# A change to a kernel

A Trainium2 kernel in raw Bass. Each change is traced through the code before it is run; then its result is given, and at the end why.

## The inputs

The reference program's inputs, by name, type and shape:

~~~text
x: float32 [16, 512, 128]
adj: float32 [16, 512, 512]
L0_gnn_w_se: float32 [3, 128]
L0_gnn_b_se: float32 [3]
L0_gnn_conv1_w: float32 [128, 128, 1]
L0_gnn_bn1_g: float32 [128]
L0_gnn_bn1_b: float32 [128]
L0_gnn_bn1_m: float32 [128]
L0_gnn_bn1_v: float32 [128]
L0_gnn_conv2_w: float32 [128, 128, 17]
L0_gnn_bn2_g: float32 [128]
L0_gnn_bn2_b: float32 [128]
L0_gnn_bn2_m: float32 [128]
L0_gnn_bn2_v: float32 [128]
L0_gnn_w_msg: float32 [128, 128]
L0_gnn_b_msg: float32 [128]
L0_gnn_w_ih: float32 [384, 256]
L0_gnn_b_ih: float32 [384]
L0_gnn_w_hh: float32 [384, 128]
L0_gnn_b_hh: float32 [384]
L1_gnn_W: float32 [128, 128]
L1_gnn_bW: float32 [128]
L1_gnn_wai: float32 [1, 128]
L1_gnn_bai: float32 [1]
L1_gnn_waj: float32 [1, 128]
L1_gnn_baj: float32 [1]
~~~

## The kernel

This version passes the check below. Parts that the changes do not touch are left out, as marked.

~~~python
import concourse.bass as bass
from concourse import mybir
from contextlib import ExitStack
F32 = mybir.dt.float32
F32R = mybir.dt.float32r
ALU = mybir.AluOpType
ACT = mybir.ActivationFunctionType
class Turn:
    def __init__(self, parity, before, prev, now, loaded, stored, layer0=True, layer1=True,
                 final=True, first0=False, first1=False):
        self.parity = parity
        self.now = now
        self.prev = prev
        self.before = before
        self.loaded = loaded
        self.stored = stored
        self.layer0, self.layer1, self.final = layer0, layer1, final
        self.first0 = first0
        self.first1 = first1
def resnorm_kernel(nc, x, adj, w_se, b_se, conv1_w, bn1_g, bn1_b, bn1_m, bn1_v, conv2_w, bn2_g,
                   bn2_b, bn2_m, bn2_v, w_msg, b_msg, w_ih, b_ih, w_hh, b_hh, W, bW, wai, bai,
                   waj, baj, out):
    G, N, D = x.shape
    P = 128
    C = N // P
    TAPS = conv2_w.shape[2]
    PAD = TAPS // 2
    SE = w_se.shape[0]
    AUG = D + 4
    KU = 4 * SE + 4
    VOFF = 32
    EPS = 1e-5
    ALPHA = 0.2
    SINK = -1e9
    MASKED = -9e15 / ALPHA
    ctx = ExitStack()
    with ctx:
        def sb(name, shape, dt=F32):
            return ctx.enter_context(nc.sbuf_tensor(name, shape, dt))
        def sem(name):
            return ctx.enter_context(nc.semaphore(name))
        ctx.enter_context(nc.allow_non_contiguous_dma("parameter vectors as columns, once"))
        ident = sb("ident", [P, P])
        half_power = sb("half_power", [P, C])
        raw_conv1 = sb("raw_conv1", [P, D])
        raw_conv2 = sb("raw_conv2", [P, D * TAPS])
        EVEN, ODD = TAPS // 2 + 1, TAPS // 2
        raw_sums = sb("raw_sums", [P, ODD, D])
        raw_msg = sb("raw_msg", [P, D])
        raw_se = sb("raw_se", [SE, D])
        raw_ih = sb("raw_ih", [P, 3, 2 * D])
        raw_hh = sb("raw_hh", [P, 3, D])
        raw_W = sb("raw_W", [P, D])
        NW = 1 + ODD + TAPS + 9
        wh = sb("wh", [P, NW, D], F32R)
        wl = sb("wl", [P, NW, D], F32R)
        CONV1, CONV_SUM, CONV2 = 0, 1, 1 + ODD
        IH_CONV, IH_MSG, HH = CONV2 + TAPS, CONV2 + TAPS + 3, CONV2 + TAPS + 6
# ... lines 59 to 72 left out
        att_w = sb("att_w", [P, 2])
# ... lines 74 to 76 left out
        adj_in = sb("adj_in", [P, C, N])
        xT = sb("xT", [P, 2, N])
        xh, xl = sb("xh", [P, N], F32R), sb("xl", [P, N], F32R)
        HALF = N // 2
        HW = HALF + PAD
# ... lines 82 to 84 left out
        x_shared = sb("x_shared", [P, N])
        msg_raw = sb("msg_raw", [P, C, AUG])
        msg = sb("msg", [P, C, D])
        s_sq = sb("s_sq", [P, C, SE])
        sq_a, sq_b = sb("sq_a", [P, C, 1]), sb("sq_b", [P, C, 1])
        uv = sb("uv", [P, C, VOFF + KU])
        U, V = sb("U", [KU, N], F32R), sb("V", [KU, N], F32R)
        E = sb("E", [P, 2, N])
        AT = sb("AT", [P, C, N])
        conv_sum = sb("conv_sum", [P, N])
        xc = sb("xc", [P, N])
        xch, xcl = sb("xch", [P, N], F32R), sb("xcl", [P, N], F32R)
# ... lines 97 to 103 left out
        x1 = sb("x1", [P, 2, C, D])
        x1h, x1l = sb("x1h", [P, N], F32R), sb("x1l", [P, N], F32R)
        z = sb("z", [P, C, AUG])
        AJ, AI = D, D + 1
        no_edge = sb("no_edge", [P, C, N])
        ajm = sb("ajm", [P, C, N])
        amax, u_max, leaky_max = sb("amax", [P, C]), sb("u_max", [P, C]), sb("leaky_max", [P, C])
        neg_max, sink_in, sink = sb("neg_max", [P, C]), sb("sink_in", [P, C]), sb("sink", [P, C])
        ai_small = sb("ai_small", [P, C])
        e_small = sb("e_small", [P, C, N])
        e = sb("e", [P, C, N])
        p = sb("p", [P, C, N])
        row_sum, den, rden = sb("row_sum", [P, C]), sb("den", [P, C]), sb("rden", [P, C])
        pT = sb("pT", [P, C, N])
        oT = sb("oT", [P, N])
        y2 = sb("y2", [P, C, D])
        stats2, mv2 = sb("stats2", [P, C, 6]), sb("mv2", [P, C, 2])
        var_eps2, rstd2 = sb("var_eps2", [P, C]), sb("rstd2", [P, C])
        out_sb = sb("out_sb", [P, C, D])
        bank = [ctx.enter_context(nc.psum_tensor(f"bank{k}", [P, N], F32)) for k in range(8)]
        B_CONV = B_R = bank[0]
        B_Z, B_IN, B_HN = bank[1], bank[2], bank[3]
        B_A, B_B = bank[4], bank[5]
        B_C, B_D = bank[6], bank[7]
        def chunk(ap, c, width=P):
            return ap[:, c * width:(c + 1) * width]
        def pair(b):
            return b[:, 0:2 * AUG].rearrange("p (c f) -> p c f", c=2)
        params_loaded, weights_loaded = sem("params_loaded"), sem("weights_loaded")
# ... lines 133 to 137 left out
        x_loaded, adj_loaded, out_free = sem("x_loaded"), sem("adj_loaded"), sem("out_free")
        s = {n: sem(n) for n in (
            "xT_mm xT_done xh_done xl_done conv1_mm h1_done h_diff_done hho_done hlo_done hhd_done hld_done "
            "msg_mm0 msg_mm1 msg_raw0 msg_raw1 msg_done "
            "uv_sh uv_sl uv_squares uv_sum1 uv_sum uv_sqh uv_sql uv_done uv_mm U_done V_done "
            "dist_mm0 dist_mm1 dist_mm2 dist_mm3 adjT_mm0 adjT_mm1 adjT_mm2 adjT_mm3 "
            "E_done0 E_done1 E_done2 E_done3 AT_done0 AT_done1 AT_done2 AT_done3 "
            "no_edge_done shared_mm x_shared_done conv2_mm conv_sum_done xc_done xch_done xcl_done nmp_mm xnh_done xnl_done "
            "hn_mm xgates_mm conv_gates_mm gates_mm ghb_done tr_done tz_done q1_done q2_done "
            "nn_done x_part_done n_part_done y_done "
            "yT_mm stats_done mv_done var_done rstd_done x1_done x1T_mm x1h_done x1l_done "
            "z_mm0 z_mm1 z_done0 z_done1 ajb_mm ai_small_done "
            "ajm_done0 ajm_done1 ajm_done2 ajm_done3 u_max_done leaky_max_done neg_max_done "
            "sink_in_done sink_done e_small0 e_small1 e_small2 e_small3 e_done0 e_done1 e_done2 "
            "e_done3 p_done0 p_done1 p_done2 p_done3 pT_mm0 pT_mm1 pT_mm2 pT_mm3 "
            "pT_done0 pT_done1 pT_done2 pT_done3 att_mm oT_done o_mm den_done rden_done "
            "y2_done stats2_done mv2_done var2_done rstd2_done out_done").split()}
        x_dram = x.rearrange("g (c p) d -> g p c d", p=P)
        adj_dram = adj.rearrange("g (c p) m -> g p c m", p=P)
        out_dram = out.rearrange("g (c p) d -> g p c d", p=P)
        def column(v):
            return v.rearrange("(p a) -> p a", a=1)
        def row_everywhere(v):
            return v.rearrange("(a n) -> a n", a=1).to_broadcast([P, v.shape[0]])
        def run_turns(eng, turn):
            turn(Turn(0, None, None, 1, 16, None, layer1=False, final=False, first0=True))
            turn(Turn(1, None, 1, 2, 32, None, final=False, first1=True))
            regs = {}
            for name in ("gm1", "g0", "g1", "g2", "s0", "s1", "s2", "s3"):
                regs[name] = eng.alloc_register(name)
            with eng.Fori(2, G, 2) as g:
                for k, name in enumerate(("gm1", "g0", "g1", "g2")):
                    eng.reg_add(regs[name], g, k - 1)
                for k in range(4):
                    eng.reg_mul(regs[f"s{k}"], regs[("gm1", "g0", "g1", "g2")[k]], 16)
                v = {name: eng.snap(r, min_val=1) for name, r in regs.items()}
                turn(Turn(0, v["gm1"], v["g0"], v["g1"], v["s2"], v["s0"]))
                turn(Turn(1, v["g0"], v["g1"], v["g2"], v["s3"], v["s1"]))
            turn(Turn(G % 2, G - 1, G, None, None, 16 * (G - 1), layer0=False))
            turn(Turn((G + 1) % 2, G, None, None, None, 16 * G, layer0=False, layer1=False))
        block = ctx.enter_context(nc.Block())
        @block.sync
        def _(sp):
            sp.dma_start(x_in[:], x_dram[0]).then_inc(x_loaded, 16)
            sp.dma_start(raw_conv1[:], conv1_w.rearrange("o i k -> o (i k)")).then_inc(weights_loaded, 16)
            sp.dma_start(raw_conv2[:], conv2_w.rearrange("o i k -> o (i k)")).then_inc(weights_loaded, 16)
            sp.dma_start(raw_msg[:], w_msg).then_inc(weights_loaded, 16)
            sp.dma_start(raw_se[:], w_se).then_inc(weights_loaded, 16)
            sp.dma_start(raw_ih[:], w_ih.rearrange("(a o) i -> o a i", a=3)).then_inc(weights_loaded, 16)
            sp.dma_start(raw_hh[:], w_hh.rearrange("(a o) i -> o a i", a=3)).then_inc(weights_loaded, 16)
            sp.dma_start(raw_W[:], W).then_inc(weights_loaded, 16)
            sp.dma_start(adj_in[:], adj_dram[0]).then_inc(adj_loaded, 16)
            def load_x(g, here):
                sp.wait_ge(s["xT_mm"], here)
                sp.dma_start(x_in[:], x_dram[g]).then_inc(x_loaded, 16)
            def load_adj(g, here):
                sp.wait_ge(s["adjT_mm3"], here)
                sp.wait_ge(s["no_edge_done"], here)
                sp.dma_start(adj_in[:], adj_dram[g]).then_inc(adj_loaded, 16)
            def store(g, here):
                sp.wait_ge(s["out_done"], here)
                sp.dma_start(out_dram[g], out_sb[:]).then_inc(out_free, 16)
            for g in range(2):
                load_x(g + 1, g + 1)
                load_adj(g + 1, g + 1)
            with sp.Fori(2, G - 1) as g:
                load_x(g + 1, g + 1)
                load_adj(g + 1, g + 1)
                store(g - 2, g - 1)
            store(G - 3, G - 2)
            store(G - 2, G - 1)
            store(G - 1, G)
            sp.wait_ge(out_free, 16 * (G + 1))
        @block.gpsimd
        def _(pool):
# ... lines 213 to 222 left out
            pool.wait_ge(constants_ready, 5)
            pool.memset(uv[:, :, 4 * SE + 2:KU], 1.0).then_inc(constants_ready, 1)
            pool.memset(uv[:, :, VOFF + 4 * SE:VOFF + 4 * SE + 2], -1.0).then_inc(constants_ready, 1)
            pool.wait_ge(weights_loaded, 7 * 16)
            taps = raw_conv2[:].rearrange("p (i k) -> p k i", k=TAPS)
            pool.tensor_tensor(raw_sums[:], taps[:, 0:2 * ODD:2, :], taps[:, 1:2 * ODD:2, :],
                               ALU.add).then_inc(taps_summed, 1)
            pool.wait_ge(setup_dve, 1)
            pool.tensor_tensor(bn_scale[:], bn_tmp[:], half_power[:, 0:2], ALU.pow).then_inc(setup_pow, 1)
            def turn(t):
# ... lines 233 to 243 left out
                    def u_view(a):
                        return uv[:, :, 2 * SE * a:2 * SE * (a + 1)].rearrange("p c (b k) -> p c b k", b=2)
                    def v_view(a):
                        return uv[:, :, VOFF:VOFF + 4 * SE].rearrange("p c (b a k) -> p c b a k", b=2, a=2)[:, :, :, a, :]
                    sv = msg_raw[:, :, D:D + SE]
                    def twice(ap):
                        return ap.rearrange("p c (b k) -> p c b k", b=1).to_broadcast([P, C, 2, SE])
# ... lines 251 to 278 left out
                    pool.tensor_scalar(uv[:, :, VOFF + 4 * SE + 2:VOFF + KU],
                                       uv[:, :, 4 * SE:4 * SE + 2], -1.0, None,
                                       ALU.mult).then_inc(s["uv_done"], 1)
                if t.layer1:
                    pool.wait_ge(s["var_done"], t.prev)
                    pool.tensor_tensor(rstd[:], var_eps[:], half_power[:], ALU.pow).then_inc(s["rstd_done"], 1)
                if t.final:
                    pool.wait_ge(s["var2_done"], t.before)
                    pool.tensor_tensor(rstd2[:], var_eps2[:], half_power[:], ALU.pow).then_inc(s["rstd2_done"], 1)
            run_turns(pool, turn)
        @block.scalar
        def _(act):
            for k, v in enumerate((bn1_g, bn1_b, bn1_m, bn1_v, bn2_g, bn2_b, bn2_m, bn2_v)):
# ... lines 292 to 302 left out
            def turn(t):
                par = t.parity
                def exp_dist(c):
                    act.wait_ge(s[f"dist_mm{c}"], t.now)
                    if c >= 2:
                        act.wait_ge(s[f"AT_done{c - 2}"], t.now)
                    elif not t.first0:
                        act.wait_ge(s[f"AT_done{c + 2}"], t.prev)
                    act.activation(E[:, c % 2, :], B_A[:], ACT.Exp).then_inc(s[f"E_done{c}"], 1)
                def p_out(c):
                    act.wait_ge(s[f"pT_mm{c}"], t.before)
                    act.activation(pT[:, :, c * P:(c + 1) * P], B_D[:].rearrange("p (m n) -> p m n", m=C),
                                   ACT.Copy).then_inc(s[f"pT_done{c}"], 1)
                if t.layer1:
                    act.wait_ge(s["hn_mm"], t.prev)
                    act.wait_ge(params_ready, 1)
# ... lines 319 to 331 left out
                if t.layer1:
# ... lines 333 to 336 left out
                    if not t.first1:
                        act.wait_ge(s["n_part_done"], t.before)
                    act.activation(tz[:], B_Z[:], ACT.Tanh, bias=gru_half[:, 1:2], scale=0.5).then_inc(s["tz_done"], 1)
                if t.final:
                    p_out(0)
                if t.layer0:
                    act.wait_ge(s["conv1_mm"], t.now)
                    act.wait_ge(params_ready, 1)
                    if t.first0:
# ... lines 346 to 356 left out
                    act.activation(hh[:, 0, PAD // 2:PAD // 2 + HALF], h1[:, 3:3 + N:2],
                                   ACT.Copy).then_inc(s["hho_done"], 1)
                if t.final:
                    p_out(2)
                if t.layer1:
                    act.wait_ge(s["q2_done"], t.prev)
                    if not t.first1:
                        act.wait_ge(s["n_part_done"], t.before)
                    act.activation(nn[:], q2[:], ACT.Tanh, bias=gru_bi[:, 2:3]).then_inc(s["nn_done"], 1)
                if t.layer0:
                    act.wait_ge(s["h_diff_done"], t.now)
                    if not t.first0:
                        act.wait_ge(s["conv2_mm"], t.prev)
                        act.wait_ge(s["hld_done"], t.prev)
                    act.activation(hh[:, 1:3, :], h_diff[:], ACT.Copy).then_inc(s["hhd_done"], 1)
                if t.layer0:
                    act.wait_ge(s["msg_raw1"], t.now)
                    if not t.first0:
                        act.wait_ge(s["nmp_mm"], t.prev)
                    act.activation(msg[:], msg_raw[:, :, 0:D], ACT.Relu).then_inc(s["msg_done"], 1)
                if t.final:
                    act.wait_ge(s["att_mm"], t.before)
                    act.activation(oT[:], B_D[:], ACT.Copy).then_inc(s["oT_done"], 1)
                if t.layer0:
                    act.wait_ge(s["uv_mm"], t.now)
# ... lines 382 to 384 left out
                if t.layer1:
                    act.wait_ge(s["x1T_mm"], t.prev)
                    if not t.first1:
                        act.wait_ge(s["z_mm1"], t.before)
                    act.activation(x1h[:], B_C[:], ACT.Copy).then_inc(s["x1h_done"], 1)
                if t.layer0:
                    exp_dist(0)
                    exp_dist(1)
                    exp_dist(2)
                    exp_dist(3)
                if t.layer1:
                    for c in range(C):
                        act.wait_ge(s[f"ajm_done{c}"], t.prev)
                        if c == 0:
                            act.wait_ge(s["ai_small_done"], t.prev)
                        if not t.first1:
                            act.wait_ge(s[f"e_done{c}"], t.before)
                        act.activation(e_small[:, c, :], ajm[:, c, :], ACT.Identity, bias=ai_small[:, c:c + 1],
                                       scale=ALPHA).then_inc(s[f"e_small{c}"], 1)
                if t.layer0:
                    act.wait_ge(s["conv_sum_done"], t.now)
                    if not t.first0:
                        act.wait_ge(s["xcl_done"], t.prev)
                    act.activation(xc[:], conv_sum[:], ACT.Relu, bias=bn_shift[:, 1:2]).then_inc(s["xc_done"], 1)
                if t.layer1:
                    act.wait_ge(s["sink_in_done"], t.prev)
                    if not t.first1:
                        act.wait_ge(s["den_done"], t.before)
                    act.activation(sink[:], sink_in[:], ACT.Exp).then_inc(s["sink_done"], 1)
                    for c in range(C):
                        act.wait_ge(s[f"e_done{c}"], t.prev)
                        if not t.first1:
                            act.wait_ge(s[f"pT_mm{c}"], t.before)
                            if c == 0:
                                act.wait_ge(s["den_done"], t.before)
                        act.activation(p[:, c, :], e[:, c, :], ACT.Exp, bias=neg_max[:, c:c + 1],
                                       accum_out=row_sum[:, c:c + 1]).then_inc(s[f"p_done{c}"], 1)
                        if t.layer0 and c == 1:
                            act.wait_ge(s["nmp_mm"], t.now)
                            if not t.first0:
                                act.wait_ge(s["gates_mm"], t.prev)
# ... lines 426 to 432 left out
        def _(dve):
# ... lines 434 to 473 left out
            def by_parity(ap):
                return ap.rearrange("p (i e) -> p e i", e=2)
            def bias_pair(b):
                return b[:].rearrange("p (c f) -> p c f", c=1).to_broadcast([P, 2, AUG])
            def turn(t):
                par = t.parity
                def mask_AT(c):
                    dve.wait_ge(s[f"E_done{c}"], t.now)
                    dve.wait_ge(s[f"adjT_mm{c}"], t.now)
                    if not t.first0:
                        dve.wait_ge(s["nmp_mm"], t.prev)
                    dve.tensor_tensor(AT[:, c, :], E[:, c % 2, :], (B_B, B_IN)[c % 2][:],
                                      ALU.mult).then_inc(s[f"AT_done{c}"], 1)
                def p_out(c):
                    dve.wait_ge(s[f"pT_mm{c}"], t.before)
                    dve.tensor_copy(pT[:, :, c * P:(c + 1) * P],
                                    B_C[:].rearrange("p (m n) -> p m n", m=C)).then_inc(s[f"pT_done{c}"], 1)
                if t.layer0:
                    dve.wait_ge(s["xh_done"], t.now)
                    dve.wait_ge(s["xT_done"], t.now)
# ... lines 494 to 504 left out
                    dve.tensor_tensor(den[:], row_sum[:], sink[:], ALU.add).then_inc(s["den_done"], 1)
# ... lines 506 to 514 left out
                if t.layer1:
                    dve.wait_ge(s["q1_done"], t.prev)
                    if not t.first1:
                        dve.wait_ge(s["nn_done"], t.before)
                    dve.tensor_tensor(q2[:], q1[:], B_IN[:], ALU.add).then_inc(s["q2_done"], 1)
                if t.final:
                    p_out(1)
                if t.layer1:
                    dve.wait_ge(s["tz_done"], t.prev)
                    if not t.first1:
# ... lines 525 to 527 left out
                if t.layer0:
# ... lines 529 to 532 left out
                    dve.tensor_tensor(hl[:, 0, body], h1[:, 3:3 + N:2], hh[:, 0, body].bitcast(F32),
                                      ALU.subtract).then_inc(s["hlo_done"], 1)
                if t.final:
                    p_out(3)
                if t.layer1:
                    dve.wait_ge(s["nn_done"], t.prev)
                    dve.wait_ge(s["tz_done"], t.prev)
# ... lines 540 to 602 left out
                if t.layer1:
                    for k, b in enumerate((B_C, B_D)):
                        dve.wait_ge(s[f"z_mm{k}"], t.prev)
                        if not t.first1:
                            dve.wait_ge(s["att_mm"], t.before)
                            dve.wait_ge(s["e_done3"], t.before)
                            dve.wait_ge(s["u_max_done"], t.before)
                        dve.tensor_tensor(z[:, 2 * k:2 * k + 2, :], pair(b), bias_pair(z_bias),
                                          ALU.add).then_inc(s[f"z_done{k}"], 1)
                    dve.wait_ge(s["z_done1"], t.prev)
                    if not t.first1:
                        dve.wait_ge(s["e_small3"], t.before)
                    dve.tensor_scalar(ai_small[:], z[:, :, AI], ALPHA, None, ALU.mult).then_inc(s["ai_small_done"], 1)
# ... lines 616 to 647 left out
                if t.layer1:
# ... lines 649 to 659 left out
                    if not t.first1:
                        dve.wait_ge(s["sink_done"], t.before)
                    dve.tensor_scalar(sink_in[:], neg_max[:], SINK, None, ALU.add).then_inc(s["sink_in_done"], 1)
                def leaky(c):
                    dve.wait_ge(s[f"e_small{c}"], t.prev)
                    if not t.first1:
                        dve.wait_ge(s[f"p_done{c}"], t.before)
                    dve.scalar_tensor_tensor(out=e[:, c, :], in0=ajm[:, c, :], scalar=z[:, c, AI:AI + 1],
                                             in1=e_small[:, c, :], op0=ALU.add,
                                             op1=ALU.max).then_inc(s[f"e_done{c}"], 1)
                if t.layer1:
                    leaky(0)
# ... lines 672 to 684 left out
                if t.layer0:
                    dve.wait_ge(s["xnh_done"], t.now)
                    if not t.first0:
                        dve.wait_ge(s["gates_mm"], t.prev)
                    dve.tensor_tensor(xnl[:], B_A[:], xnh[:].bitcast(F32), ALU.subtract).then_inc(s["xnl_done"], 1)
                if t.layer0:
                    dve.wait_ge(adj_loaded, t.loaded)
                    if t.layer1:
                        dve.wait_ge(s["ajm_done3"], t.prev)
                    dve.tensor_scalar(no_edge[:], adj_in[:], 0.0, MASKED, ALU.is_le,
                                      ALU.mult).then_inc(s["no_edge_done"], 1)
            def layer_norm_stats(when, src, ready, stats, mv, var_eps, tag, eps):
                dve.wait_ge(s[ready], when)
                for c in range(C):
                    last = dve.bn_stats(stats[:, c, :], src[:, c * P:(c + 1) * P])
                last.then_inc(s[f"stats{tag}_done"], 1)
                dve.wait_ge(constants_ready, 1)
                dve.wait_ge(s[f"stats{tag}_done"], when)
                for c in range(C):
                    last = dve.bn_aggr(mv[:, c, :], stats[:, c, :])
                last.then_inc(s[f"mv{tag}_done"], 1)
                dve.wait_ge(s[f"mv{tag}_done"], when)
                dve.tensor_scalar(var_eps[:], mv[:, :, 1], eps, None, ALU.add).then_inc(s[f"var{tag}_done"], 1)
            run_turns(dve, turn)
        @block.tensor
        def _(pe):
            def three(out, w, r, start, stop):
                pe.matmul(out, w[0], r[0], start=start, stop=False)
                pe.matmul(out, w[0], r[1], start=False, stop=False)
                return pe.matmul(out, w[1], r[0], start=False, stop=stop)
            def weight(k):
                return wh[:, k, :], wl[:, k, :]
            conv2_by_tap = raw_conv2[:].rearrange("p (i k) -> p i k", k=TAPS)
            raws = [raw_conv1[:]] + [raw_sums[:, a, :] for a in range(ODD)] + [conv2_by_tap[:, :, k] for k in range(TAPS)] \
                + [raw_ih[:, a, 0:D] for a in range(3)] + [raw_ih[:, a, D:2 * D] for a in range(3)] \
                + [raw_hh[:, a, :] for a in range(3)]
            pe.wait_ge(constants_ready, 1)
            pe.wait_ge(weights_loaded, 7 * 16)
            pe.wait_ge(params_loaded, 18 * 16)
            pe.transpose(B_C[:, 0:D], raw_msg[:], ident[:])
            pe.transpose(B_C[:, D:D + SE], raw_se[:], ident[0:SE, 0:SE])
            pe.transpose(B_C[:, 256:256 + D], raw_W[:], ident[:])
            pe.matmul(B_C[:, 256 + D:256 + D + 2], raw_W[:], att_w[:], start=True, stop=True)
            pe.matmul(B_D[:, 0:2], bW_col[:].to_broadcast([P, P]), att_w[:], start=True,
                      stop=True).then_inc(att_folded, 1)
            pe.wait_ge(taps_summed, 1)
            for k, raw in enumerate(raws):
# ... lines 732 to 738 left out
            CONVS = 3 * EVEN - 1
            X, XC, XN = (xh, xl), (xch, xcl), (xnh, xnl)
            def full(pr):
                return pr[0][:], pr[1][:]
            def turn(t):
                par = t.parity
                def conv2(first, end):
                    for k in range(first, end):
                        a, part = k % EVEN, k // EVEN
                        if k == EVEN:
                            pe.wait_ge(s["hld_done"], t.now)
                        w = ((CONV_SUM + a if a < ODD else CONV2 + TAPS - 1), CONV2 + 2 * a, CONV2 + 2 * a + 1)[part]
                        last = three((B_Z[:, 0:HALF], B_CONV[:, 0:HALF], B_CONV[:, HALF:N])[part], weight(w),
                                     (hh[:, part, a:a + HALF], hl[:, part, a:a + HALF]),
                                     a == 0, a == (EVEN, EVEN, ODD)[part] - 1)
                        if k == EVEN - 1:
                            last.then_inc(s["shared_mm"], 1)
                    if end == CONVS:
                        last.then_inc(s["conv2_mm"], 1)
# ... lines 758 to 775 left out
                def p_turn(c):
                    b = B_D if c % 2 == 0 else B_C
                    pe.wait_ge(s[f"p_done{c}"], t.before)
                    if c >= 2:
                        pe.wait_ge(s[f"pT_done{c - 2}"], t.before)
                    for m in range(C):
                        last = pe.transpose(chunk(b, m), p[:, c, m * P:(m + 1) * P], ident[:])
                    last.then_inc(s[f"pT_mm{c}"], 1)
                if t.layer0:
                    pe.wait_ge(x_loaded, t.loaded)
# ... lines 786 to 823 left out
                if t.layer1:
                    pe.wait_ge(s["y_done"], t.prev)
                    if t.final:
                        pe.wait_ge(s["pT_done3"], t.before)
                    for c in range(C):
                        last = pe.transpose(chunk(B_C, c), y[:, c * P:(c + 1) * P], ident[:])
                    last.then_inc(s["yT_mm"], 1)
                if t.final:
                    pe.wait_ge(s["pT_done2"], t.before)
                    pe.wait_ge(s["pT_done3"], t.before)
                    for c in range(C):
                        last = pe.matmul(B_D[:], z[:, c, 0:D], pT[:, c, :], start=(c == 0), stop=(c == C - 1))
                    last.then_inc(s["att_mm"], 1)
                if t.layer0:
                    conv2(4, 9)
# ... lines 839 to 878 left out
                if t.layer0:
                    conv2(17, 19)
                    dist_adj(3)
                    conv2(19, CONVS)
                    pe.wait_ge(s["x_shared_done"], t.now)
                    three(B_Z[:], weight(HH + 1), full(X), True, False)
                    pe.wait_ge(s["msg_done"], t.now)
                    pe.wait_ge(s["AT_done3"], t.now)
                    for c in range(C):
                        last = pe.matmul(B_A[:], msg[:, c, :], AT[:, c, :], start=(c == 0), stop=(c == C - 1))
                    last.then_inc(s["nmp_mm"], 1)
                    pe.wait_ge(s["conv_sum_done"], t.now)
                    three(B_R[:], weight(HH), full(X), True, False).then_inc(s["xgates_mm"], 1)
                    pe.wait_ge(s["xcl_done"], t.now)
                    three(B_Z[:], weight(IH_CONV + 1), full(XC), False, False)
# ... lines 894 to 896 left out
_IN = ['x', 'adj', 'L0_gnn_w_se', 'L0_gnn_b_se', 'L0_gnn_conv1_w', 'L0_gnn_bn1_g', 'L0_gnn_bn1_b',
# ... lines 898 to 901 left out
def kernel(**inputs):
# ... lines 903 to 908 left out
    for name in _IN:
        a = _np.ascontiguousarray(inputs[name])
        arrays[f"in_{name}_dram"] = a
        args.append(nc.dram_tensor(f"in_{name}_dram", a.shape, _mybir.dt.from_np(a.dtype),
                                   kind="ExternalInput").ap())
    out = nc.dram_tensor("out_dram", inputs["x"].shape, _mybir.dt.float32, kind="ExternalOutput").ap()
# ... lines 915 to 918 left out
~~~

## The check

Each version is built for the chip and then run in the instruction-level simulator with its race detector on. The run must end, and the outputs must be finite and agree with the reference within bounds. A version can fail by a data race, a semaphore race, a deadlock, NaN or inf, wrong values, a read of memory that it has not written, or a refusal by the build. The simulator fills memory that was never written with NaN and refuses most reads of bytes that still belong to an earlier tile.

## Change 1, to the kernel above

~~~diff
--- before.py
+++ after.py
@@ -42,15 +42,18 @@
         ctx.enter_context(nc.allow_non_contiguous_dma("parameter vectors as columns, once"))
         ident = sb("ident", [P, P])
         half_power = sb("half_power", [P, C])
-        raw_conv1 = sb("raw_conv1", [P, D])
-        raw_conv2 = sb("raw_conv2", [P, D * TAPS])
+        masked = sb("masked", [P, 2, C, N])
+        no_edge, ajm = masked[:, 0, :, :], masked[:, 1, :, :]
+        mask_words = masked[:].rearrange("p a c n -> p (a c n)")
+        scores = sb("scores", [P, C, N])
+        score_words = scores[:].rearrange("p c n -> p (c n)")
         EVEN, ODD = TAPS // 2 + 1, TAPS // 2
-        raw_sums = sb("raw_sums", [P, ODD, D])
-        raw_msg = sb("raw_msg", [P, D])
-        raw_se = sb("raw_se", [SE, D])
-        raw_ih = sb("raw_ih", [P, 3, 2 * D])
-        raw_hh = sb("raw_hh", [P, 3, D])
-        raw_W = sb("raw_W", [P, D])
+        raw_conv2 = mask_words[:, 0:D * TAPS]
+        raw_sums = mask_words[:, D * TAPS:D * (TAPS + ODD)].rearrange("p (a o) -> p a o", a=ODD)
+        raw_conv1, raw_msg, raw_W = (score_words[:, k * D:(k + 1) * D] for k in range(3))
+        raw_se = score_words[0:SE, 3 * D:4 * D]
+        raw_ih = score_words[:, 4 * D:10 * D].rearrange("p (a i) -> p a i", a=3)
+        raw_hh = score_words[:, 10 * D:13 * D].rearrange("p (a i) -> p a i", a=3)
         NW = 1 + ODD + TAPS + 9
         wh = sb("wh", [P, NW, D], F32R)
         wl = sb("wl", [P, NW, D], F32R)
@@ -85,12 +88,14 @@
         x_shared = sb("x_shared", [P, N])
         msg_raw = sb("msg_raw", [P, C, AUG])
         msg = sb("msg", [P, C, D])
+        msgh, msgl = sb("msgh", [P, C, D], F32R), sb("msgl", [P, C, D], F32R)
         s_sq = sb("s_sq", [P, C, SE])
         sq_a, sq_b = sb("sq_a", [P, C, 1]), sb("sq_b", [P, C, 1])
         uv = sb("uv", [P, C, VOFF + KU])
         U, V = sb("U", [KU, N], F32R), sb("V", [KU, N], F32R)
         E = sb("E", [P, 2, N])
-        AT = sb("AT", [P, C, N])
+        AT = sb("AT", [P, 2, N])
+        ATh, ATl = sb("ATh", [P, C, N], F32R), sb("ATl", [P, C, N], F32R)
         conv_sum = sb("conv_sum", [P, N])
         xc = sb("xc", [P, N])
         xch, xcl = sb("xch", [P, N], F32R), sb("xcl", [P, N], F32R)
@@ -104,17 +109,13 @@
         x1 = sb("x1", [P, 2, C, D])
         x1h, x1l = sb("x1h", [P, N], F32R), sb("x1l", [P, N], F32R)
         z = sb("z", [P, C, AUG])
+        zh, zl = sb("zh", [P, C, D], F32R), sb("zl", [P, C, D], F32R)
         AJ, AI = D, D + 1
-        no_edge = sb("no_edge", [P, C, N])
-        ajm = sb("ajm", [P, C, N])
         amax, u_max, leaky_max = sb("amax", [P, C]), sb("u_max", [P, C]), sb("leaky_max", [P, C])
         neg_max, sink_in, sink = sb("neg_max", [P, C]), sb("sink_in", [P, C]), sb("sink", [P, C])
         ai_small = sb("ai_small", [P, C])
-        e_small = sb("e_small", [P, C, N])
-        e = sb("e", [P, C, N])
-        p = sb("p", [P, C, N])
+        pTh, pTl = sb("pTh", [P, C, N], F32R), sb("pTl", [P, C, N], F32R)
         row_sum, den, rden = sb("row_sum", [P, C]), sb("den", [P, C]), sb("rden", [P, C])
-        pT = sb("pT", [P, C, N])
         oT = sb("oT", [P, N])
         y2 = sb("y2", [P, C, D])
         stats2, mv2 = sb("stats2", [P, C, 6]), sb("mv2", [P, C, 2])
@@ -138,19 +139,19 @@
         x_loaded, adj_loaded, out_free = sem("x_loaded"), sem("adj_loaded"), sem("out_free")
         s = {n: sem(n) for n in (
             "xT_mm xT_done xh_done xl_done conv1_mm h1_done h_diff_done hho_done hlo_done hhd_done hld_done "
-            "msg_mm0 msg_mm1 msg_raw0 msg_raw1 msg_done "
+            "msg_mm0 msg_mm1 msg_raw0 msg_raw1 msg_done msgh_done msgl_done "
             "uv_sh uv_sl uv_squares uv_sum1 uv_sum uv_sqh uv_sql uv_done uv_mm U_done V_done "
             "dist_mm0 dist_mm1 dist_mm2 dist_mm3 adjT_mm0 adjT_mm1 adjT_mm2 adjT_mm3 "
-            "E_done0 E_done1 E_done2 E_done3 AT_done0 AT_done1 AT_done2 AT_done3 "
+            "E_done0 E_done1 E_done2 E_done3 AT_done0 AT_done1 AT_done2 AT_done3 ATh_done0 ATh_done1 ATh_done2 ATh_done3 ATl_done0 ATl_done1 ATl_done2 ATl_done3 "
             "no_edge_done shared_mm x_shared_done conv2_mm conv_sum_done xc_done xch_done xcl_done nmp_mm xnh_done xnl_done "
             "hn_mm xgates_mm conv_gates_mm gates_mm ghb_done tr_done tz_done q1_done q2_done "
             "nn_done x_part_done n_part_done y_done "
             "yT_mm stats_done mv_done var_done rstd_done x1_done x1T_mm x1h_done x1l_done "
-            "z_mm0 z_mm1 z_done0 z_done1 ajb_mm ai_small_done "
+            "z_mm0 z_mm1 z_done0 z_done1 zh_done zl_done ajb_mm ai_small_done "
             "ajm_done0 ajm_done1 ajm_done2 ajm_done3 u_max_done leaky_max_done neg_max_done "
             "sink_in_done sink_done e_small0 e_small1 e_small2 e_small3 e_done0 e_done1 e_done2 "
             "e_done3 p_done0 p_done1 p_done2 p_done3 pT_mm0 pT_mm1 pT_mm2 pT_mm3 "
-            "pT_done0 pT_done1 pT_done2 pT_done3 att_mm oT_done o_mm den_done rden_done "
+            "pTh_done0 pTh_done1 pTh_done2 pTh_done3 pTl_done0 pTl_done1 pTl_done2 pTl_done3 att_mm oT_done o_mm den_done rden_done "
             "y2_done stats2_done mv2_done var2_done rstd2_done out_done").split()}
         x_dram = x.rearrange("g (c p) d -> g p c d", p=P)
         adj_dram = adj.rearrange("g (c p) m -> g p c m", p=P)
@@ -179,13 +180,13 @@
         @block.sync
         def _(sp):
             sp.dma_start(x_in[:], x_dram[0]).then_inc(x_loaded, 16)
-            sp.dma_start(raw_conv1[:], conv1_w.rearrange("o i k -> o (i k)")).then_inc(weights_loaded, 16)
-            sp.dma_start(raw_conv2[:], conv2_w.rearrange("o i k -> o (i k)")).then_inc(weights_loaded, 16)
-            sp.dma_start(raw_msg[:], w_msg).then_inc(weights_loaded, 16)
-            sp.dma_start(raw_se[:], w_se).then_inc(weights_loaded, 16)
-            sp.dma_start(raw_ih[:], w_ih.rearrange("(a o) i -> o a i", a=3)).then_inc(weights_loaded, 16)
-            sp.dma_start(raw_hh[:], w_hh.rearrange("(a o) i -> o a i", a=3)).then_inc(weights_loaded, 16)
-            sp.dma_start(raw_W[:], W).then_inc(weights_loaded, 16)
+            sp.dma_start(raw_conv1, conv1_w.rearrange("o i k -> o (i k)")).then_inc(weights_loaded, 16)
+            sp.dma_start(raw_conv2, conv2_w.rearrange("o i k -> o (i k)")).then_inc(weights_loaded, 16)
+            sp.dma_start(raw_msg, w_msg).then_inc(weights_loaded, 16)
+            sp.dma_start(raw_se, w_se).then_inc(weights_loaded, 16)
+            sp.dma_start(raw_ih, w_ih.rearrange("(a o) i -> o a i", a=3)).then_inc(weights_loaded, 16)
+            sp.dma_start(raw_hh, w_hh.rearrange("(a o) i -> o a i", a=3)).then_inc(weights_loaded, 16)
+            sp.dma_start(raw_W, W).then_inc(weights_loaded, 16)
             sp.dma_start(adj_in[:], adj_dram[0]).then_inc(adj_loaded, 16)
             def load_x(g, here):
                 sp.wait_ge(s["xT_mm"], here)
@@ -224,8 +225,8 @@
             pool.memset(uv[:, :, 4 * SE + 2:KU], 1.0).then_inc(constants_ready, 1)
             pool.memset(uv[:, :, VOFF + 4 * SE:VOFF + 4 * SE + 2], -1.0).then_inc(constants_ready, 1)
             pool.wait_ge(weights_loaded, 7 * 16)
-            taps = raw_conv2[:].rearrange("p (i k) -> p k i", k=TAPS)
-            pool.tensor_tensor(raw_sums[:], taps[:, 0:2 * ODD:2, :], taps[:, 1:2 * ODD:2, :],
+            taps = raw_conv2.rearrange("p (i k) -> p k i", k=TAPS)
+            pool.tensor_tensor(raw_sums, taps[:, 0:2 * ODD:2, :], taps[:, 1:2 * ODD:2, :],
                                ALU.add).then_inc(taps_summed, 1)
             pool.wait_ge(setup_dve, 1)
             pool.tensor_tensor(bn_scale[:], bn_tmp[:], half_power[:, 0:2], ALU.pow).then_inc(setup_pow, 1)
@@ -279,12 +280,34 @@
                     pool.tensor_scalar(uv[:, :, VOFF + 4 * SE + 2:VOFF + KU],
                                        uv[:, :, 4 * SE:4 * SE + 2], -1.0, None,
                                        ALU.mult).then_inc(s["uv_done"], 1)
+                def AT_low(c):
+                    pool.wait_ge(s[f"ATh_done{c}"], t.now)
+                    if not t.first0:
+                        pool.wait_ge(s["nmp_mm"], t.prev)
+                    pool.tensor_tensor(ATl[:, c, :], AT[:, c % 2, :], ATh[:, c, :].bitcast(F32),
+                                       ALU.subtract).then_inc(s[f"ATl_done{c}"], 1)
                 if t.layer1:
                     pool.wait_ge(s["var_done"], t.prev)
                     pool.tensor_tensor(rstd[:], var_eps[:], half_power[:], ALU.pow).then_inc(s["rstd_done"], 1)
+                if t.layer0:
+                    pool.wait_ge(s["msgh_done"], t.now)
+                    if not t.first0:
+                        pool.wait_ge(s["nmp_mm"], t.prev)
+                    pool.tensor_tensor(msgl[:], msg[:], msgh[:].bitcast(F32), ALU.subtract).then_inc(s["msgl_done"], 1)
+                    AT_low(0)
                 if t.final:
                     pool.wait_ge(s["var2_done"], t.before)
                     pool.tensor_tensor(rstd2[:], var_eps2[:], half_power[:], ALU.pow).then_inc(s["rstd2_done"], 1)
+                if t.layer0:
+                    AT_low(1)
+                if t.layer1:
+                    pool.wait_ge(s["zh_done"], t.prev)
+                    if not t.first1:
+                        pool.wait_ge(s["att_mm"], t.before)
+                    pool.tensor_tensor(zl[:], z[:, :, 0:D], zh[:].bitcast(F32), ALU.subtract).then_inc(s["zl_done"], 1)
+                if t.layer0:
+                    AT_low(2)
+                    AT_low(3)
             run_turns(pool, turn)
         @block.scalar
         def _(act):
@@ -311,8 +334,14 @@
                     act.activation(E[:, c % 2, :], B_A[:], ACT.Exp).then_inc(s[f"E_done{c}"], 1)
                 def p_out(c):
                     act.wait_ge(s[f"pT_mm{c}"], t.before)
-                    act.activation(pT[:, :, c * P:(c + 1) * P], B_D[:].rearrange("p (m n) -> p m n", m=C),
-                                   ACT.Copy).then_inc(s[f"pT_done{c}"], 1)
+                    act.activation(pTh[:, :, c * P:(c + 1) * P],
+                                   (B_D, B_C)[c % 2][:].rearrange("p (m n) -> p m n", m=C),
+                                   ACT.Copy).then_inc(s[f"pTh_done{c}"], 1)
+                def AT_high(c):
+                    act.wait_ge(s[f"AT_done{c}"], t.now)
+                    if not t.first0:
+                        act.wait_ge(s["nmp_mm"], t.prev)
+                    act.activation(ATh[:, c, :], AT[:, c % 2, :], ACT.Copy).then_inc(s[f"ATh_done{c}"], 1)
                 if t.layer1:
                     act.wait_ge(s["hn_mm"], t.prev)
                     act.wait_ge(params_ready, 1)
@@ -339,6 +368,7 @@
                     act.activation(tz[:], B_Z[:], ACT.Tanh, bias=gru_half[:, 1:2], scale=0.5).then_inc(s["tz_done"], 1)
                 if t.final:
                     p_out(0)
+                    p_out(1)
                 if t.layer0:
                     act.wait_ge(s["conv1_mm"], t.now)
                     act.wait_ge(params_ready, 1)
@@ -358,6 +388,7 @@
                                    ACT.Copy).then_inc(s["hho_done"], 1)
                 if t.final:
                     p_out(2)
+                    p_out(3)
                 if t.layer1:
                     act.wait_ge(s["q2_done"], t.prev)
                     if not t.first1:
@@ -372,8 +403,12 @@
                 if t.layer0:
                     act.wait_ge(s["msg_raw1"], t.now)
                     if not t.first0:
+                        act.wait_ge(s["msgl_done"], t.prev)
+                    act.activation(msg[:], msg_raw[:, :, 0:D], ACT.Relu).then_inc(s["msg_done"], 1)
+                    act.wait_ge(s["msg_done"], t.now)
+                    if not t.first0:
                         act.wait_ge(s["nmp_mm"], t.prev)
-                    act.activation(msg[:], msg_raw[:, :, 0:D], ACT.Relu).then_inc(s["msg_done"], 1)
+                    act.activation(msgh[:], msg[:], ACT.Copy).then_inc(s["msgh_done"], 1)
                 if t.final:
                     act.wait_ge(s["att_mm"], t.before)
                     act.activation(oT[:], B_D[:], ACT.Copy).then_inc(s["oT_done"], 1)
@@ -390,18 +425,29 @@
                 if t.layer0:
                     exp_dist(0)
                     exp_dist(1)
+                    AT_high(0)
                     exp_dist(2)
+                    AT_high(1)
+                if t.layer1:
+                    act.wait_ge(s["z_done1"], t.prev)
+                    if not t.first1:
+                        act.wait_ge(s["att_mm"], t.before)
+                        act.wait_ge(s["zl_done"], t.before)
+                    act.activation(zh[:], z[:, :, 0:D], ACT.Copy).then_inc(s["zh_done"], 1)
+                if t.layer0:
                     exp_dist(3)
+                    AT_high(2)
                 if t.layer1:
                     for c in range(C):
                         act.wait_ge(s[f"ajm_done{c}"], t.prev)
                         if c == 0:
                             act.wait_ge(s["ai_small_done"], t.prev)
                         if not t.first1:
-                            act.wait_ge(s[f"e_done{c}"], t.before)
-                        act.activation(e_small[:, c, :], ajm[:, c, :], ACT.Identity, bias=ai_small[:, c:c + 1],
+                            act.wait_ge(s[f"pT_mm{c}"], t.before)
+                        act.activation(scores[:, c, :], ajm[:, c, :], ACT.Identity, bias=ai_small[:, c:c + 1],
                                        scale=ALPHA).then_inc(s[f"e_small{c}"], 1)
                 if t.layer0:
+                    AT_high(3)
                     act.wait_ge(s["conv_sum_done"], t.now)
                     if not t.first0:
                         act.wait_ge(s["xcl_done"], t.prev)
@@ -414,10 +460,8 @@
                     for c in range(C):
                         act.wait_ge(s[f"e_done{c}"], t.prev)
                         if not t.first1:
-                            act.wait_ge(s[f"pT_mm{c}"], t.before)
-                            if c == 0:
-                                act.wait_ge(s["den_done"], t.before)
-                        act.activation(p[:, c, :], e[:, c, :], ACT.Exp, bias=neg_max[:, c:c + 1],
+                            act.wait_ge(s["den_done"], t.before)
+                        act.activation(scores[:, c, :], scores[:, c, :], ACT.Exp, bias=neg_max[:, c:c + 1],
                                        accum_out=row_sum[:, c:c + 1]).then_inc(s[f"p_done{c}"], 1)
                         if t.layer0 and c == 1:
                             act.wait_ge(s["nmp_mm"], t.now)
@@ -480,14 +524,21 @@
                 def mask_AT(c):
                     dve.wait_ge(s[f"E_done{c}"], t.now)
                     dve.wait_ge(s[f"adjT_mm{c}"], t.now)
-                    if not t.first0:
-                        dve.wait_ge(s["nmp_mm"], t.prev)
-                    dve.tensor_tensor(AT[:, c, :], E[:, c % 2, :], (B_B, B_IN)[c % 2][:],
+                    if c >= 2:
+                        dve.wait_ge(s[f"ATh_done{c - 2}"], t.now)
+                        dve.wait_ge(s[f"ATl_done{c - 2}"], t.now)
+                    elif not t.first0:
+                        dve.wait_ge(s[f"ATh_done{c + 2}"], t.prev)
+                        dve.wait_ge(s[f"ATl_done{c + 2}"], t.prev)
+                    dve.tensor_tensor(AT[:, c % 2, :], E[:, c % 2, :], (B_B, B_IN)[c % 2][:],
                                       ALU.mult).then_inc(s[f"AT_done{c}"], 1)
                 def p_out(c):
                     dve.wait_ge(s[f"pT_mm{c}"], t.before)
-                    dve.tensor_copy(pT[:, :, c * P:(c + 1) * P],
-                                    B_C[:].rearrange("p (m n) -> p m n", m=C)).then_inc(s[f"pT_done{c}"], 1)
+                    dve.wait_ge(s[f"pTh_done{c}"], t.before)
+                    here = pTh[:, :, c * P:(c + 1) * P]
+                    dve.tensor_tensor(pTl[:, :, c * P:(c + 1) * P],
+                                      (B_D, B_C)[c % 2][:].rearrange("p (m n) -> p m n", m=C), here.bitcast(F32),
+                                      ALU.subtract).then_inc(s[f"pTl_done{c}"], 1)
                 if t.layer0:
                     dve.wait_ge(s["xh_done"], t.now)
                     dve.wait_ge(s["xT_done"], t.now)
@@ -518,6 +569,7 @@
                         dve.wait_ge(s["nn_done"], t.before)
                     dve.tensor_tensor(q2[:], q1[:], B_IN[:], ALU.add).then_inc(s["q2_done"], 1)
                 if t.final:
+                    p_out(0)
                     p_out(1)
                 if t.layer1:
                     dve.wait_ge(s["tz_done"], t.prev)
@@ -533,6 +585,7 @@
                     dve.tensor_tensor(hl[:, 0, body], h1[:, 3:3 + N:2], hh[:, 0, body].bitcast(F32),
                                       ALU.subtract).then_inc(s["hlo_done"], 1)
                 if t.final:
+                    p_out(2)
                     p_out(3)
                 if t.layer1:
                     dve.wait_ge(s["nn_done"], t.prev)
@@ -604,7 +657,8 @@
                     for k, b in enumerate((B_C, B_D)):
                         dve.wait_ge(s[f"z_mm{k}"], t.prev)
                         if not t.first1:
-                            dve.wait_ge(s["att_mm"], t.before)
+                            dve.wait_ge(s["zl_done"], t.before)
+                            dve.wait_ge(s["zh_done"], t.before)
                             dve.wait_ge(s["e_done3"], t.before)
                             dve.wait_ge(s["u_max_done"], t.before)
                         dve.tensor_tensor(z[:, 2 * k:2 * k + 2, :], pair(b), bias_pair(z_bias),
@@ -662,10 +716,8 @@
                     dve.tensor_scalar(sink_in[:], neg_max[:], SINK, None, ALU.add).then_inc(s["sink_in_done"], 1)
                 def leaky(c):
                     dve.wait_ge(s[f"e_small{c}"], t.prev)
-                    if not t.first1:
-                        dve.wait_ge(s[f"p_done{c}"], t.before)
-                    dve.scalar_tensor_tensor(out=e[:, c, :], in0=ajm[:, c, :], scalar=z[:, c, AI:AI + 1],
-                                             in1=e_small[:, c, :], op0=ALU.add,
+                    dve.scalar_tensor_tensor(out=scores[:, c, :], in0=ajm[:, c, :], scalar=z[:, c, AI:AI + 1],
+                                             in1=scores[:, c, :], op0=ALU.add,
                                              op1=ALU.max).then_inc(s[f"e_done{c}"], 1)
                 if t.layer1:
                     leaky(0)
@@ -691,7 +743,7 @@
                     dve.wait_ge(adj_loaded, t.loaded)
                     if t.layer1:
                         dve.wait_ge(s["ajm_done3"], t.prev)
-                    dve.tensor_scalar(no_edge[:], adj_in[:], 0.0, MASKED, ALU.is_le,
+                    dve.tensor_scalar(no_edge, adj_in[:], 0.0, MASKED, ALU.is_le,
                                       ALU.mult).then_inc(s["no_edge_done"], 1)
             def layer_norm_stats(when, src, ready, stats, mv, var_eps, tag, eps):
                 dve.wait_ge(s[ready], when)
@@ -714,17 +766,17 @@
                 return pe.matmul(out, w[1], r[0], start=False, stop=stop)
             def weight(k):
                 return wh[:, k, :], wl[:, k, :]
-            conv2_by_tap = raw_conv2[:].rearrange("p (i k) -> p i k", k=TAPS)
-            raws = [raw_conv1[:]] + [raw_sums[:, a, :] for a in range(ODD)] + [conv2_by_tap[:, :, k] for k in range(TAPS)] \
+            conv2_by_tap = raw_conv2.rearrange("p (i k) -> p i k", k=TAPS)
+            raws = [raw_conv1] + [raw_sums[:, a, :] for a in range(ODD)] + [conv2_by_tap[:, :, k] for k in range(TAPS)] \
                 + [raw_ih[:, a, 0:D] for a in range(3)] + [raw_ih[:, a, D:2 * D] for a in range(3)] \
                 + [raw_hh[:, a, :] for a in range(3)]
             pe.wait_ge(constants_ready, 1)
             pe.wait_ge(weights_loaded, 7 * 16)
             pe.wait_ge(params_loaded, 18 * 16)
-            pe.transpose(B_C[:, 0:D], raw_msg[:], ident[:])
-            pe.transpose(B_C[:, D:D + SE], raw_se[:], ident[0:SE, 0:SE])
-            pe.transpose(B_C[:, 256:256 + D], raw_W[:], ident[:])
-            pe.matmul(B_C[:, 256 + D:256 + D + 2], raw_W[:], att_w[:], start=True, stop=True)
+            pe.transpose(B_C[:, 0:D], raw_msg, ident[:])
+            pe.transpose(B_C[:, D:D + SE], raw_se, ident[0:SE, 0:SE])
+            pe.transpose(B_C[:, 256:256 + D], raw_W, ident[:])
+            pe.matmul(B_C[:, 256 + D:256 + D + 2], raw_W, att_w[:], start=True, stop=True)
             pe.matmul(B_D[:, 0:2], bW_col[:].to_broadcast([P, P]), att_w[:], start=True,
                       stop=True).then_inc(att_folded, 1)
             pe.wait_ge(taps_summed, 1)
@@ -777,9 +829,9 @@
                     b = B_D if c % 2 == 0 else B_C
                     pe.wait_ge(s[f"p_done{c}"], t.before)
                     if c >= 2:
-                        pe.wait_ge(s[f"pT_done{c - 2}"], t.before)
+                        pe.wait_ge(s[f"pTl_done{c - 2}"], t.before)
                     for m in range(C):
-                        last = pe.transpose(chunk(b, m), p[:, c, m * P:(m + 1) * P], ident[:])
+                        last = pe.transpose(chunk(b, m), scores[:, c, m * P:(m + 1) * P], ident[:])
                     last.then_inc(s[f"pT_mm{c}"], 1)
                 if t.layer0:
                     pe.wait_ge(x_loaded, t.loaded)
@@ -824,15 +876,17 @@
                 if t.layer1:
                     pe.wait_ge(s["y_done"], t.prev)
                     if t.final:
-                        pe.wait_ge(s["pT_done3"], t.before)
+                        pe.wait_ge(s["pTl_done3"], t.before)
                     for c in range(C):
                         last = pe.transpose(chunk(B_C, c), y[:, c * P:(c + 1) * P], ident[:])
                     last.then_inc(s["yT_mm"], 1)
                 if t.final:
-                    pe.wait_ge(s["pT_done2"], t.before)
-                    pe.wait_ge(s["pT_done3"], t.before)
-                    for c in range(C):
-                        last = pe.matmul(B_D[:], z[:, c, 0:D], pT[:, c, :], start=(c == 0), stop=(c == C - 1))
+                    pe.wait_ge(s["pTl_done2"], t.before)
+                    pe.wait_ge(s["pTl_done3"], t.before)
+                    pe.wait_ge(s["zl_done"], t.before)
+                    for c in range(C):
+                        last = three(B_D[:], (zh[:, c, :], zl[:, c, :]), (pTh[:, c, :], pTl[:, c, :]),
+                                     c == 0, c == C - 1)
                     last.then_inc(s["att_mm"], 1)
                 if t.layer0:
                     conv2(4, 9)
@@ -882,10 +936,12 @@
                     conv2(19, CONVS)
                     pe.wait_ge(s["x_shared_done"], t.now)
                     three(B_Z[:], weight(HH + 1), full(X), True, False)
-                    pe.wait_ge(s["msg_done"], t.now)
-                    pe.wait_ge(s["AT_done3"], t.now)
-                    for c in range(C):
-                        last = pe.matmul(B_A[:], msg[:, c, :], AT[:, c, :], start=(c == 0), stop=(c == C - 1))
+                    pe.wait_ge(s["msgl_done"], t.now)
+                    for c in range(C):
+                        pe.wait_ge(s[f"ATh_done{c}"], t.now)
+                        pe.wait_ge(s[f"ATl_done{c}"], t.now)
+                        last = three(B_A[:], (msgh[:, c, :], msgl[:, c, :]), (ATh[:, c, :], ATl[:, c, :]),
+                                     c == 0, c == C - 1)
                     last.then_inc(s["nmp_mm"], 1)
                     pe.wait_ge(s["conv_sum_done"], t.now)
                     three(B_R[:], weight(HH), full(X), True, False).then_inc(s["xgates_mm"], 1)
~~~

### Trace

1. Hunks in order.
- Allocation: `masked` holds `no_edge` and `ajm`. `scores` replaces `e_small`, `e` and `p`. The raw weights become views of both. `msgh/msgl`, `ATh/ATl`, `zh/zl`, `pTh/pTl` are new, and `AT` shrinks to 2 slots.
- Semaphores: names for those halves are added and `pT_done*` is replaced.
- SP and Pool setup use the raw views.
- Pool turn: `AT_low`, `msgl`, `zl`.
- ACT: `p_out` for all c into `pTh`, reading B_D/B_C; `AT_high`, `msgh`, `zh`; `e_small` and Exp work in `scores`.
- DVE: `mask_AT` has slot waits, `p_out` writes `pTl`, z waits change, `leaky` works in place, `no_edge` loses `[:]`.
- PE: setup views, `p_turn` from `scores`, `att_mm` and `nmp_mm` through `three`, with new waits.

2. Sizes. `L0_gnn_conv2_w` is [128, 128, 17], which gives TAPS 17, EVEN 9, ODD 8, so `conv2(19, CONVS)` has `CONVS = 3 * EVEN - 1` = 26. B_D as `[P, N]` in one bank with C = N/128 gives N = 512, C = 4, D = 128. The raw views in `mask_words` end at 25·128 = 3200 words of 4096; those in `score_words` end at 13·128 = 1664 of 2048. The views do not overlap. Per partition the change is about +4 (msg) +12 (AT) +4 (z) +8 (pT) −16 (scores) −19 (raw) = −7 KiB. Space closes.

3. Can `no_edge` or `ajm` overwrite raw weights still being read? Pool reads them before `taps_summed`; PE waits for it and transposes in program order before turn 0. DVE's `no_edge` in turn 0 follows `dve.wait_ge(s["xnh_done"], t.now)`, which depends on PE's `nmp_mm` work of that turn. Matmuls complete in program order by the Trainium skill's TensorE page, so the raw reads have ended. `scores` is first written in turn 1, later still. Closed.

4. `scores` in place. ACT's scaled copy waits `pT_mm{c}` at before, so the transposes of the older values have ended. DVE `leaky` waits `e_small{c}`; ACT's Exp waits `e_done{c}`; PE waits `p_done{c}`. Turn 1 has no before and no older content. In turn 2 (now 3, prev 2, before 1), `pT_mm{c}` = 1 comes from PE's `p_turn` in that same turn. Each handoff has a semaphore. `row_sum` is held by `den_done`. Closed.

5. `pTh`/`pTl`. ACT waits `pT_mm{c}`; DVE waits that and `pTh_done{c}`, so the two do not read the bank together. `p_turn(2)` waits `pTl_done0`, `p_turn(3)` waits `pTl_done1`, and att waits 2 and 3. All four chunks are covered. The older `att_mm` precedes the new `pT_mm` in PE order. Can this deadlock? `pTl_done0` sits after `q2`, where `p_out(1)` already sat and `p_turn(3)` already depended on it; nothing printed has `q2` depend on `p_turn(2)`. The PE positions of `p_turn` are left out. No printed cycle.

6. `z` halves. z is rewritten after `zl_done`, `zh_done` and `e_done3` at before. `zh` and `zl` wait `att_mm` at before, and att waits `zl_done`, which follows `zh_done`. `msg` is rewritten after `msgl_done` at prev; `msgh` waits `msg_done`, even on one engine, and `nmp_mm` at prev. PE waits `msgl_done`. Closed.

7. `AT` slots. For c = 2, `mask_AT` waits `ATh_done0` and `ATl_done0` at now; for c = 0 in turn 1 it waits those of c = 2 at prev 1. `ATh`/`ATl` are rewritten after `nmp_mm` at prev. All Pool operands are in SBUF, which is legal for it. Pool reaches `AT_low(1)` only after `var2_done` at before; the DVE place of those statistics is left out, so no cycle can be shown.

8. `nmp_mm` and its target bank. Before, PE waited `AT_done3` and then wrote B_A. Now c = 0 needs only `msgl_done`, `ATh_done0`, `ATl_done0`, and `three(B_A[:], ..., c == 0, ...)` starts writing B_A there. Who reads B_A last? `act.activation(E[:, c % 2, :], B_A[:], ACT.Exp)` for c = 3. `AT_done3` came from `mask_AT(3)`, which waits `E_done3`, so the old wait held B_A for that read as well as holding AT.

9. Does any new wait give the same order at c = 0? ACT issues exp 0, exp 1, `AT_high(0)`, exp 2, `AT_high(1)`, `zh`, then exp 3. `ATh_done0` fires before exp 3 is even issued. `ATl_done0` depends on `ATh_done0` and `msgl`, whose ACT source `msgh` also precedes every exp. So PE can issue `dist_adj(3)`, the last convs and the B_Z product, and then overwrite B_A while exp 3 has not started, or is reading. The waits for c = 3 come after three chunks have been written.

10. Could `pe.wait_ge(s["x_shared_done"], t.now)` close it? `x_shared` evacuates `shared_mm`, signalled at k = 8 inside `conv2(4, 9)`, long before `dist_adj(3)`. Its instruction is left out. Only if it sat on DVE after `mask_AT(3)` would it imply `E_done3`. Its data are ready much earlier, so an earlier place is more likely, yet this cannot be settled. No other printed wait between `dist_adj(3)` and the first B_A write mentions E or `AT_done3`.

11. Consequence. The Trainium skill's PSUM page says a TensorE write and a ScalarE read of one bank and quadrant at once raise a collision, and asks for semaphores by bank. Here the two accesses are unordered and cover the same bytes, from turn 0 onward.

12. Weighing. Storage reuse, in-place scores and split halves close on printed waits. The one fault found is the lost order between exp 3's read of B_A and the first `nmp` product, which the race detector should meet in the first turn. It would be absent only if the unseen `x_shared` copy lies behind `mask_AT(3)`. The forecast is a data race on B_A.

Verdict before the run: it fails with a data race (chance of passing: 36 in 100).

### Result

The version failed with a data race.

~~~text
PsumBankConflict: PSUM bank conflict (core 0): PE WRITE(bank4) and the earlier Activation READ(bank4) both use PSUM bank 4, partitions 0-31, and nothing orders them: the earlier instruction is Activation instruction #32 and engine PE is only synchronized with Activation instructions through #30.
Prior Instruction I-409 : ACT Activation wait:S[AT_done1]>=1 out=[dt.float32@E_set+512:[[1024, 128], [1, 512]]] in=[dt.float32@bank4_set:[[512, 128], [1, 512]], 0, 1, 0] func=ActivationFunctionType.Exp  update:S[E_done3]++1
Current Instruction I-1893 :  PE Matmult wait:S[ATl_done0]>=1 out=[dt.float32@bank4_set:[[512, 128], [1, 512]]] in=[dt.float32r@ATh_set:[[2048, 128], [1, 512]], dt.float32r@msgh_set:[[512, 128], [1, 128]]] start_tensor_calc=True stop_tensor_calc=False tile_size=(128, 128) tile_position=(0, 0) 
~~~

## Trying a fix

Step 9 found this fault. Instruction #32, exp 3, reads `B_A` (bank4); I-1893 is the c = 0 `nmp` product, held only by `ATl_done0`, with ACT known through #30. PE must wait for `E_done3`, the read's own completion, before that product.

~~~diff
--- before.py
+++ after.py
@@ -938,4 +938,5 @@
                     three(B_Z[:], weight(HH + 1), full(X), True, False)
                     pe.wait_ge(s["msgl_done"], t.now)
+                    pe.wait_ge(s["E_done3"], t.now)
                     for c in range(C):
                         pe.wait_ge(s[f"ATh_done{c}"], t.now)
~~~

PE now starts the `B_A` product only after exp 3 has finished reading. The wait adds no cycle: PE already waits `ATh_done3`, which implies `E_done3`, before it signals `nmp_mm`, and the products in between signal nothing. Later turns may still show a fault the first one hid: Pool's `AT_low(1)` stands behind `var2_done`, whose place on DVE is not printed, and setup code is left out. The printed handoffs otherwise close, so a pass is more likely. Chance of passing: 77 in 100.

The patched version passed the check.

The run confirms that ordering the first `nmp` product after `E_done3` closes the conflict, and that no later fault or deadlock shows in the check; the patched version was not run on a chip. It cures the fault without excess order, since the first product overwrites all of `B_A`. It gives up only the overlap of the early chunks' products with exp 3, and keeps the per-chunk waits. The forecast's risk at `var2_done` rested on left-out lines. The try's "held only by `ATl_done0`" names just the wait on the reported instruction. The waits for `msgl_done` and `ATh_done0` stand before it, and neither of them implies `E_done3`.

## Why change 1 failed

The deciding rule is the Trainium skill's PSUM page: a TensorE write and a ScalarE read of one bank and quadrant need a semaphore between them. Before the change `pe.wait_ge(s["AT_done3"], t.now)` supplied it, because `mask_AT(3)` itself waits for the read's completion.

On a chip an overlap would raise a collision and spoil the read, by that page, and a PE write that came earlier would destroy the distances. Whether the timing produces either was not run.

The trace in hindsight. The forecast was right, and steps 8 and 9 decided it.

Step 9 says that "`ATh_done0` fires before exp 3 is even issued". What counts is that `ATh_done0` comes from an earlier ACT instruction and so does not imply `E_done3`.

The other numbers recount: -7 KiB, 3200 and 1664 words, k = 8.

Step 10 left `x_shared_done` open because its instruction is left out. Its "Only if it sat on DVE after `mask_AT(3)`", repeated in step 12, is too narrow: a copy on ACT after exp 3 would also have ordered PE behind that read. The result settles that it gives PE no order after exp 3. Steps 5 and 7 left possible cycles at unprinted lines; the patched version, which keeps those waits, met no deadlock in the check.

To carry over. When a wait on the last of several chunks is split into waits per chunk, list every buffer and PSUM bank the old wait protected, including the bank being written. For each, find the first instruction after the split that touches it, and check that the order in front of that instruction still covers the earlier reads and writes that conflict with it. A bank that the first chunk writes has to be covered before the first chunk, while a buffer that only a later chunk touches can be covered by that chunk's wait.
